# A change to a kernel

A Trainium2 kernel in raw Bass. Each change is traced through the code before it is run; then its result is given, and at the end why.

## The inputs

From the reference program:

~~~python
kernel_name = 'mk_seq_postln_d1_jaxref_r4_e1f632'
~~~

The reference program's inputs, by name, type and shape:

~~~text
L0_attn_X: float32 [8, 1024, 256]
L0_attn_W_Q: float32 [256, 256]
L0_attn_W_K: float32 [256, 256]
L0_attn_W_V: float32 [256, 256]
L0_ffn_w_gate: float32 [704, 256]
L0_ffn_w_up: float32 [704, 256]
L0_ffn_w_down: float32 [256, 704]
~~~

## The kernel

This version passes the check below. Parts that the changes do not touch are left out, as marked.

~~~python
from contextlib import ExitStack
import concourse.bass as bass
from concourse import mybir
F32 = mybir.dt.float32
F32R = mybir.dt.float32r
ALU = mybir.AluOpType
ACT = mybir.ActivationFunctionType
AX_X = mybir.AxisListType.X
NB = 8
L = 1024
D = 256
F = 704
P = 128
QB = 16
NT = L // P
TILES = NB * NT
DH = D // P
CW = 512
FC = 6
FP = FC * P
FH = F // 2
LAST = F - (FC - 1) * P
GAMMA = 0.9
EPS = 1e-5
DTW = 2 * L - P
MAGIC = 2.0 ** 22
SUBNORMAL = 1.5
FLOOR = SUBNORMAL * MAGIC
TIES_DOWN = 1.0 + 2.0 ** -22
MIN_SCALE = 1e-12
LAG = 5
OPEN = 3
WARM = 34
BLOCKS = 5
LAST_TILE = TILES - 1
SPLIT = (384, 320)
SPLIT_AT = (0, 384)
PARTS = 3
PART = (240, 240, 224)
PART_AT = (0, 240, 480)
def half_of(b):
    return (b + 1) % 2
def live(i):
    return 0 <= i < TILES
def wait(eng, sem, value):
    if value > 0:
        eng.wait_ge(sem, value)
def rotation(s):
    b, j = divmod(s, NT)
    if j == 0 and b < NB:
        return 0, 2 * b + 1
    if b < NB - 1 and j in (2, 4, 6):
        return {2: (1, 2 * b + 2), 4: (0, 2 * b + 2), 6: (1, 2 * b + 3)}[j]
    return None
def rotation_count(which, c):
    return 4 * (c // 2) + 2 * (c % 2) + (1 - which) - 3
def values_chunk(s):
    b, j = divmod(s, NT)
    return {3: 2 * b + 2, 7: 2 * b + 3}.get(j) if b < NB - 1 else None
def split_chunk(s):
    b, j = divmod(s, NT)
    return {1: 2 * b + 2, 5: 2 * b + 3}.get(j) if b < NB - 1 else None
def rotation_is_urgent(s):
    return s % NT == NT - 1
def build(nc, x, xt, wq, wk, wv, wg, wu, wd, decay, rope, ident_in, out):
    x_chunks = xt.rearrange("q (a p) n -> q p a n", p=P)
    x_tiles = x.rearrange("b (n p) d -> (b n) p d", p=P)
    out_tiles = out.rearrange("b (n p) d -> (b n) p d", p=P)
    with ExitStack() as ctx:
        def sb(name, shape, dt=F32):
            return ctx.enter_context(nc.sbuf_tensor(name, shape, dt))
        def sb_before(name, shape):
            with nc.sbuf_tensor(name, shape, F32) as t:
                return t
        def ps(name, shape):
            return ctx.enter_context(nc.psum_tensor(name, shape, F32))
        def sem(name):
            return ctx.enter_context(nc.semaphore(name))
        wqkv_h = sb("wqkv_h", [P, DH, 3 * D], F32R)
        wqkv_l = sb("wqkv_l", [P, DH, 3 * D], F32R)
        wgu_h = sb("wgu_h", [P, DH, 2, F], F32R)
        wgu_l = sb("wgu_l", [P, DH, 2, F], F32R)
        wd_h = sb("wd_h", [P, FC, D], F32R)
        wd_l = sb("wd_l", [P, FC, D], F32R)
        w_first = sb_before("first_gate_up", [P, 2, 2, 2 * D])
        k_h = sb("k_h", [P, 2 * DH * L], F32R)
        w_last = sb_before("last_gate_up", [P, 2, 2 * D])
        k_l = sb("k_l", [P, 2 * DH * L], F32R)
        w_down = sb_before("first_down", [P, 2, FP])
        v_h = sb("v_h", [P, 2 * NT * D], F32R)
        rope_first = sb_before("first_rope", [P, 4, CW])
        v_l = sb("v_l", [P, 2 * NT * D], F32R)
        q_h = sb("q_h", [P, 2, DH, CW], F32R)
        q_l = sb("q_l", [P, 2, DH, CW], F32R)
        xt_h = sb("xt_h", [P, DH, CW], F32R)
        xt_l = sb("xt_l", [P, DH, CW], F32R)
        pt_h = sb("pt_h", [P, NT, P], F32R)
        pt_l = sb("pt_l", [P, NT, P], F32R)
        xqt_h = sb("xqt_h", [P, DH, P], F32R)
        xqt_l = sb("xqt_l", [P, DH, P], F32R)
        ht_h = sb("ht_h", [P, FC, P], F32R)
        ht_l = sb("ht_l", [P, FC - 1, P], F32R)
        ident = sb("ident_sb", [P, P])
        decay_t = sb("decay_t", [P, DTW])
        rope_t = sb("rope_t", [P, 4, CW])
        xin = sb("xin", [P, DH, CW])
        xres = sb("xres", [P, D])
        prob = sb("prob", [P, L])
        rot_a = sb("rot_a", [P, 2, CW])
        rot_b = sb("rot_b", [P, 2, CW])
        x1 = sb("x1", [P, 4, D])
        xv = sb("xv", [P, D])
        th = sb("th", [P, F])
        h = sb("h", [P, 2, FP])
        r2 = sb("r2", [P, D])
        yout = sb("yout", [P, D])
        nmax = sb("nmax", [P, 2])
        esum = sb("esum", [P, 2])
        rinv = sb("rinv", [P, 1])
        nm1 = sb("nm1", [P, 1])
        sq1 = sb("sq1", [P, 1])
        ve1 = sb("ve1", [P, 1])
        rs1 = sb("rs1", [P, 1])
        nm2 = sb("nm2", [P, 1])
        sq2 = sb("sq2", [P, 1])
        ve2 = sb("ve2", [P, 1])
        rs2 = sb("rs2", [P, 1])
        nb2 = sb("nb2", [P, 1])
        xsc = sb("xsc", [P, 3, D // QB])
        hsc = sb("hsc", [P, 3, F // QB])
        mhalf = sb("mhalf", [P, 1])
        ps_s = ps("ps_s", [P, 2, CW])
        ps_t = ps("ps_t", [P, 2, 4, P])
        ps_g = ps("ps_g", [P, 2, CW])
        ps_oy = ps("ps_oy", [P, 2, CW])
        ps_o = ps_oy[:, 0]
        ps_y = ps_oy[:, 1]
        r1 = ps_o[:, 0:D]
        r1_scratch = ps_o[:, D:2 * D]
        he = ps_t[:].rearrange("p a b n -> p (a b n)")[:, 0:F]
        xin_in = sem("xin_in")
        xres_in = sem("xres_in")
        rope_in = sem("rope_in")
        ident_arrived = sem("ident_arrived")
        decay_arrived = sem("decay_arrived")
        wqkv_arrived = [sem("wk_arrived"), sem("wq_arrived"), sem("wv_arrived")]
        w_arrived = [sem("w_arrived%d" % n) for n in range(4)]
        first_x_arrived = [sem("first_x_arrived%d" % c) for c in range(2)]
        first_rope_arrived = [sem("first_rope_arrived%d" % n) for n in range(2)]
        first_p_done = [sem("first_%s_done" % n) for n in ("k0", "q0", "k1", "v0", "v1")]
        first_xh_done = [sem("first_xh_done%d" % c) for c in range(2)]
        first_xl_done = [sem("first_xl_done%d" % c) for c in range(2)]
        first_mul_done = [sem("first_mul_done%d" % r) for r in range(3)]
        first_rot_done = [sem("first_rot_done%d" % r) for r in range(3)]
        first_kqh_done = [sem("first_kqh_done%d" % r) for r in range(3)]
        first_kql_done = [sem("first_kql_done%d" % r) for r in range(3)]
        first_vh_done = [sem("first_vh_done%d" % c) for c in range(2)]
        warm_set = sem("warm_set")
        minus_ident_set = sem("minus_ident_set")
        first_vrest_done = [sem("first_vrest_done%d" % c) for c in range(2)]
        first_vl_done = [sem("first_vl_done%d" % c) for c in range(2)]
        out_stored = sem("out_stored")
        s_done = sem("s_done")
        pt_done = sem("pt_done")
        o_done = sem("o_done")
        xqt_done = sem("xqt_done")
        gu_done = sem("gu_done")
        ht_done = sem("ht_done")
        y_done = sem("y_done")
        k_done = sem("k_done")
        q_done = sem("q_done")
        v_done = sem("v_done")
        wt_done = sem("wt_done")
        exp_done = sem("exp_done")
        pth_done = sem("pth_done")
        xqth_done = sem("xqth_done")
        hth_done = sem("hth_done")
        xth_done = sem("xth_done")
        tanh_done = sem("tanh_done")
        kqh_done = sem("kqh_done")
        vh_done = sem("vh_done")
        habs_done = sem("habs_done")
        xabs_done = sem("xabs_done")
        wqkvh_done = sem("wqkvh_done")
        wth_done = sem("wth_done")
        max_done = sem("max_done")
        ptl_done = sem("ptl_done")
        rinv_done = sem("rinv_done")
        r1_done = sem("r1_done")
        nm1_done = sem("nm1_done")
        sq1_done = sem("sq1_done")
        ve1_done = sem("ve1_done")
        x1_done = sem("x1_done")
        xmax_done = sem("xmax_done")
        xscale_done = sem("xscale_done")
        xinv_done = sem("xinv_done")
        xshift_done = sem("xshift_done")
        xgrid_done = sem("xgrid_done")
        xqtl_done = sem("xqtl_done")
        silu_done = sem("silu_done")
        h_done = sem("h_done")
        hmax_done = sem("hmax_done")
        hscale_done = sem("hscale_done")
        hinv_done = sem("hinv_done")
        nm2_done = sem("nm2_done")
        sq2_done = sem("sq2_done")
        nb2_done = sem("nb2_done")
        wabs_done = sem("wabs_done")
        wmax_done = sem("wmax_done")
        wscale_done = sem("wscale_done")
        winv_done = sem("winv_done")
        wpad_set = sem("wpad_set")
        wcopy_done = sem("wcopy_done")
        wshift_done = sem("wshift_done")
        wgrid_done = sem("wgrid_done")
        hshift_done = sem("hshift_done")
        htl_done = sem("htl_done")
        r2_done = sem("r2_done")
        ve2_done = sem("ve2_done")
        y2_done = sem("y2_done")
        xtl_done = sem("xtl_done")
        vl_done = sem("vl_done")
        rotmul_done = sem("rotmul_done")
        wqkvl_done = sem("wqkvl_done")
        wtl_done = sem("wtl_done")
        wquant_done = sem("wquant_done")
# ... lines 227 to 263 left out
        def x_magnitude_at(i):
            if i == LAST_TILE:
                return ps_o[:, D:2 * D]
            return ps_s[:, 0, 0:D] if i == LAST_TILE - 1 else ps_y[:, D:2 * D]
        def xqt_at(i):
            return x_magnitude_at(i).rearrange("p (h n) -> p h n", h=DH)
        def gate_up_at(i, r):
            bank = ps_s[:, 1] if r == 2 and i == LAST_TILE - 1 else ps_g[:, r % 2]
            return bank[:, 0:2 * PART[r]].rearrange("p (g n) -> p g n", g=2)
        def last_gate_up_at(r):
            return (ps_g, ps_s)[r][:, :, 0:SPLIT[r]]
        def part(r):
            return slice(PART_AT[r], PART_AT[r] + PART[r])
        last_y = ps_g[:, 1, 0:D]
        last_out = rot_b[:, 0, 0:D]
        last_moments = (rot_b[:, 1, 0:6], rot_b[:, 1, 8:14])
# ... lines 280 to 285 left out
        last_h = [h[:, LAST_TILE % 2, SPLIT_AT[r]:SPLIT_AT[r] + SPLIT[r]] for r in range(2)]
        last_he = (ps_o[:, 0:SPLIT[0]], ps_g[:, 0, 0:SPLIT[1]])
        last_ht_h = xt_h[:].rearrange("p a n -> p (a n)")[:, 0:FP].rearrange("p (c n) -> p c n", c=FC)
        last_ht_l = xt_l[:].rearrange("p a n -> p (a n)")[:, 0:FP].rearrange("p (c n) -> p c n", c=FC)
# ... lines 290 to 293 left out
        first_w_at = (slice(D, 2 * D), slice(0, D), slice(2 * D, 3 * D))
        ps_t_pair = ps_t[:].rearrange("p a b n -> p a (b n)")
        first_bank = (ps_g[:], ps_s[:], ps_t_pair)
        first_cos = (rot_a[:], h[:, :, 0:CW], prob[:].rearrange("p (a n) -> p a n", a=2))
        first_sin = (rot_b[:], ps_s[:], ps_t_pair)
        first_table = (rope_first[:, 2:4], rope_first[:, 0:2], rope_t[:, 2:4])
        first_v_bank = (ps_g[:], ps_t_pair)
        minus_ident = ht_h[:, 0, :]
        warm = ht_h[:, 1:3, :].rearrange("p a n -> p (a n)")
        def first_turned(t, r, a):
            if r == 1:
                return t[:, 0, a]
            at = half_of(0) * (DH * L) + a * L + (CW if r == 2 else 0)
            return t[:, at:at + CW]
        WG = FC + 3
        w_units = "p (u n) -> p u n"
        w_scale_buffers = (r2, yout, xv, hsc, r2)
        def w_values(m):
            if m == 2:
                return w_last[:]
            return w_first[:, m] if m < 2 else w_down[:, :, (m - 3) * FH:(m - 2) * FH]
        def w_magnitude(m):
            return ps_oy[:, :, 0:CW if m < 3 else FH]
        def w_scale(m, which):
            n = (CW if m < 3 else FH) // QB
            t = w_scale_buffers[m][:]
            if m == 3:
                t = t.rearrange("p a n -> p (a n)")
            return t[:, which * 2 * n:(which + 1) * 2 * n]
        def w_max(m):
            n = 2 * (CW if m < 3 else FH) // QB
            return ps_oy[:, 0, 0:n] if m == 2 else ps_t_pair[:, m % 3, 0:n]
        def w_blocks(t):
            return t.rearrange("p u (n k) -> p u n k", k=QB)
        def w_spread(m, which):
            n = (CW if m < 3 else FH) // QB
            return w_scale(m, which).rearrange(w_units, u=2).unsqueeze(3).to_broadcast([P, 2, n, QB])
        def w_bank(g):
            return ps_g[:, g % 2].rearrange("p (a n) -> p a n", a=4)
        @block.sync
        def _(sp):
            def load_gate_up(m):
                for g, w in enumerate((wg, wu)):
                    sp.dma_start(w_values(m)[:, :, g * D:(g + 1) * D],
                                 w[2 * m * P:2 * (m + 1) * P, :].rearrange("(u p) d -> p u d", p=P))\
                        .then_inc(w_arrived[m], 16)
            def load_last_gate_up():
                for g, w in enumerate((wg, wu)):
                    sp.dma_start(w_values(2)[:, 0, g * D:(g + 1) * D], w[4 * P:5 * P, :]).then_inc(w_arrived[2], 16)
                    sp.dma_start(w_values(2)[0:LAST, 1, g * D:(g + 1) * D], w[5 * P:F, :]).then_inc(w_arrived[2], 16)
            def load_projection(n):
                sp.dma_start(first_w[n].rearrange("p (a n) -> p a n", a=DH),
                             (wk, wq, wv)[n].rearrange("(a p) n -> p a n", p=P)).then_inc(wqkv_arrived[n], 16)
# ... lines 347 to 358 left out
            def step(s):
                b, j = divmod(s, NT)
                if live(s):
                    wait(sp, r1_done, s)
                    sp.dma_start(xres[:], x_tiles[s]).then_inc(xres_in, 16)
                if j in (0, 2) and b < NB - 1:
                    c = 2 * b + 2 + j // 2
                    if c == 2:
                        sp.wait_ge(first_xl_done[0], 1)
                    else:
                        sp.wait_ge(xtl_done, c - 2)
                    sp.dma_start(xin[:], x_chunks[c]).then_inc(xin_in, 16)
                if j in (1, 5) and b < NB - 1:
                    sp.wait_ge(rotmul_done, 8 * b + (2 if j == 1 else 6))
                    sp.dma_start(rope_t[:], rope[j // 4]).then_inc(rope_in, 16)
                i = s - LAG
                if live(i) and i < LAST_TILE:
                    wait(sp, y2_done, i + 1)
                    sp.dma_start(out_tiles[i], yout[:]).then_inc(out_stored, 16)
            for s in range(TILES + LAG):
                step(s)
            sp.wait_ge(last_out_done, 1)
            sp.dma_start(out_tiles[LAST_TILE], last_out).then_inc(out_stored, 16)
            sp.wait_ge(out_stored, 16 * TILES)
        @block.tensor
        def _(pe):
            def product(dst, terms, last_inc, start=True, stop=True):
                n = len(terms)
                for i, (a_h, a_l, b_h, b_l) in enumerate(terms):
                    pe.matmul(dst, a_h, b_h, start=(start and i == 0), stop=False)
                    pe.matmul(dst, a_h, b_l, start=False, stop=False)
                    mm = pe.matmul(dst, a_l, b_h, start=False, stop=(stop and i == n - 1))
                if last_inc is not None:
                    mm.then_inc(last_inc, 1)
            def transposes(dst, sources, done):
                for i, src in enumerate(sources):
                    r = src.shape[0]
                    mm = pe.transpose(dst[:, i, 0:r], src, ident[0:r, 0:r])
                mm.then_inc(done, 1)
            def project(which, bank, xs, done):
                for m in range(2):
                    cols = slice(which * D + m * P, which * D + (m + 1) * P)
                    product(bank[:, m, :],
                            [(wqkv_h[:, a, cols], wqkv_l[:, a, cols], xs[0][:, a, :], xs[1][:, a, :])
                             for a in range(DH)], done if m == 1 else None)
            def values(bank, xs, done):
                for n in range(4):
                    rows = slice(n * P, (n + 1) * P)
                    product(bank[:, n // 2, (n % 2) * D:(n % 2 + 1) * D],
                            [(xs[0][:, a, rows], xs[1][:, a, rows], wqkv_h[:, a, 2 * D:], wqkv_l[:, a, 2 * D:])
                             for a in range(DH)], done if n % 2 else None)
            def first_values(c):
                bank, xs = first_v_bank[c], first_xt[c]
                for n in range(4):
                    rows = slice(n * P, (n + 1) * P)
                    product(bank[:, n // 2, (n % 2) * D:(n % 2 + 1) * D],
                            [(xs[0][:, a, rows], xs[1][:, a, rows], wqkv_h[:, a, 2 * D:], wqkv_l[:, a, 2 * D:])
                             for a in range(DH)], first_p_done[3 + c] if n % 2 else None, start=n % 2 == 0, stop=n % 2 == 1)
            def first_values_rest(c):
                pe.wait_ge(minus_ident_set, 1)
                pe.wait_ge(first_vh_done[c], 1)
                at = half_of(0) * (NT * D) + c * 4 * D
                for n in range(2):
                    mm = pe.matmul(first_v_bank[c][:, n, :], minus_ident,
                                   v_h[:, at + 2 * n * D:at + 2 * (n + 1) * D], start=False, stop=True,
                                   skip_group_check=True)
                mm.then_inc(first_vrest_done[c], 1)
            def first_keys():
                bank, xs = first_bank[0], first_xt[0]
                cols = [slice(D + m * P, D + (m + 1) * P) for m in range(2)]
                pe.wait_ge(wqkvh_done, 1)
                pe.wait_ge(first_xh_done[0], 1)
                for m in range(2):
                    for a in range(DH):
                        pe.matmul(bank[:, m, :], wqkv_h[:, a, cols[m]], xs[0][:, a, :], start=a == 0, stop=False)
                pe.wait_ge(first_xl_done[0], 1)
                for m in range(2):
                    for a in range(DH):
                        pe.matmul(bank[:, m, :], wqkv_h[:, a, cols[m]], xs[1][:, a, :], start=False, stop=False)
                pe.wait_ge(wqkvl_done, 1)
                for m in range(2):
                    for a in range(DH):
                        mm = pe.matmul(bank[:, m, :], wqkv_l[:, a, cols[m]], xs[0][:, a, :], start=False,
                                       stop=a == DH - 1)
                mm.then_inc(first_p_done[0], 1)
            def weight_transposes(g):
                if g < FC:
                    pe.wait_ge(wquant_done, g // 2 + 1)
                    r = LAST if g == FC - 1 else P
                    sources = [w_values(g // 2)[0:r, g % 2, n * P:(n + 1) * P] for n in range(4)]
                else:
                    pe.wait_ge(wquant_done, BLOCKS)
                    sources = [w_down[:, u, c * P:(c + 1) * P] for c in (2 * (g - FC), 2 * (g - FC) + 1)
                               for u in range(2)]
                if g < 2:
                    pe.wait_ge(first_vl_done[0], 1)
                else:
                    pe.wait_ge(wtl_done, g - 1)
                if g in (2, 3):
                    pe.wait_ge(rotmul_done, 2)
                transposes(w_bank(g), sources, wt_done)
            def scores(i, kc):
                if live(i):
                    b, j = divmod(i, NT)
                    if i == 0 and kc == 0:
                        pe.wait_ge(first_kql_done[0], 2)
                        pe.wait_ge(first_kql_done[1], 2)
                    if i == 0 and kc == 1:
                        pe.wait_ge(first_kql_done[2], 2)
                    wait(pe, kql_done, 4 * b - (1 - kc) if j < 4 else 4 * b + 1)
                    wait(pe, exp_done, i)
                    def key(t, a):
                        at = half_of(b) * (DH * L) + a * L + kc * CW
                        return t[:, at:at + CW]
                    cols = slice((j % 4) * P, (j % 4 + 1) * P)
                    product(ps_s[:, kc, :],
                            [(q_h[:, j // 4, a, cols], q_l[:, j // 4, a, cols], key(k_h, a), key(k_l, a))
                             for a in range(DH)], s_done if kc == 1 else None)
            def prob_transposes(i, g):
                if live(i):
                    wait(pe, decayed, 2 * i + g + 1)
                    wait(pe, htl_done, 2 * (i - 3) + g + 1)
                    if i == 0:
                        pe.wait_ge(first_vl_done[1], 1)
                    transposes(ps_t[:, g], [prob[:, n * P:(n + 1) * P] for n in range(4 * g, 4 * g + 4)], pt_done)
            def over_keys(i, tiles):
                def val(t, n):
                    at = half_of(i // NT) * (NT * D) + n * D
                    return t[:, at:at + D]
                return [(pt_h[:, n, :], pt_l[:, n, :], val(v_h, n), val(v_l, n)) for n in tiles]
            def values_product_first(i):
                if live(i):
                    wait(pe, ptl_done, 2 * i + 1)
                    wait(pe, vl_done, 2 * (i // NT))
                    wait(pe, x1_done, i)
# ... lines 494 to 497 left out
            def values_product_second(i):
                if live(i):
                    wait(pe, ptl_done, 2 * i + 2)
                    product(ps_o[:, 0:D], over_keys(i, range(NT // 2, NT)), o_done, start=False)
            def x1_transposes(i):
                if live(i):
                    wait(pe, xq_done, i + 1)
                    transposes(xqt_at(i), [xv[:, a * P:(a + 1) * P] for a in range(DH)], xqt_done)
# ... lines 506 to 512 left out
                    else:
                        wait(pe, h_done, PARTS * i)
                    if i == 0:
                        pe.wait_ge(wtl_done, FC)
                    product(gate_up_at(i, r),
                            [(xqt_h[:, a, :], xqt_l[:, a, :], wgu_h[:, a, :, part(r)], wgu_l[:, a, :, part(r)])
                             for a in range(DH)], gu_done)
            def h_transposes(i, g):
                if live(i):
                    wait(pe, hq_done, 2 * i + g + 1)
                    if g == 0 and live(i + 2):
                        wait(pe, ptl_done, 2 * (i + 2) + 2)
                    transposes(ps_t[:, g], [h[:, i % 2, n * P:(n + 1) * P] for n in ((0, 1, 2, 3), (4, 5))[g]],
                               ht_done)
            def down(i):
                if live(i):
                    wait(pe, htl_done, 2 * i + 2)
                    wait(pe, r2_done, i)
                    if i + 2 < LAST_TILE - 1:
                        wait(pe, xqtl_done, i + 3)
                    if i == 0:
                        pe.wait_ge(wtl_done, WG)
                    product(ps_y[:, 0:D], [(ht_h[:, n, :], ht_l[:, n, :], wd_h[:, n, :], wd_l[:, n, :])
                                           for n in range(FC - 1)], None, stop=False)
                    pe.matmul(ps_y[:, 0:D], ht_h[:, FC - 1, :], wd_h[:, FC - 1, :], start=False, stop=False)
                    mm = pe.matmul(ps_y[:, 0:D], ht_h[:, FC - 1, :], wd_l[:, FC - 1, :], start=False, stop=True)
                    if i == LAST_TILE - 3:
                        mm = unused_products(ps_y[:, D:2 * D], 18)
                    mm.then_inc(y_done, 1)
            def unused_products(dst, n):
                for _ in range(n):
                    mm = pe.matmul(dst, wd_h[:, 0, 0:P], wd_h[:, 1, :], start=True, stop=True)
                return mm
            def last_gate_up(r):
                wait(pe, xqtl_done, TILES)
                wait(pe, h_done, PARTS * LAST_TILE - 1 + r)
                for g in range(2):
                    cols = slice(SPLIT_AT[r], SPLIT_AT[r] + SPLIT[r])
                    product(last_gate_up_at(r)[:, g],
                            [(xqt_h[:, a, :], xqt_l[:, a, :], wgu_h[:, a, g, cols], wgu_l[:, a, g, cols])
                             for a in range(DH)], last_gu_done if g == 1 else None)
            def last_h_transposes(r):
                pe.wait_ge(last_hq_done, r + 1)
                wait(pe, htl_done, 2 * LAST_TILE)
                transposes(ps_t[:, r], [h[:, LAST_TILE % 2, n * P:(n + 1) * P] for n in range(3 * r, 3 * r + 3)],
                           last_ht_done)
            def last_down(r):
                pe.wait_ge(last_htl_done, r + 1)
                if r == 0:
                    product(last_y, [(last_ht_h[:, n, :], last_ht_l[:, n, :], wd_h[:, n, :], wd_l[:, n, :])
                                     for n in range(3)], None, stop=False)
                else:
                    product(last_y, [(last_ht_h[:, n, :], last_ht_l[:, n, :], wd_h[:, n, :], wd_l[:, n, :])
                                     for n in range(3, FC - 1)], None, start=False, stop=False)
                    pe.matmul(last_y, last_ht_h[:, FC - 1, :], wd_h[:, FC - 1, :], start=False, stop=False)
                    pe.matmul(last_y, last_ht_h[:, FC - 1, :], wd_l[:, FC - 1, :], start=False, stop=True)\
                        .then_inc(last_y_done, 1)
            def project_next(which, c):
                if c == 1:
                    pe.wait_ge(first_xl_done[1], 1)
                else:
                    pe.wait_ge(xtl_done, c - 1)
                project(which, ps_g, (xt_h, xt_l), k_done if which else q_done)
            def values_next(c):
                pe.wait_ge(xtl_done, c - 1)
                values(ps_g, (xt_h, xt_l), v_done)
            pe.wait_ge(warm_set, 1)
            for n in range(WARM):
                mm = pe.matmul(ps_s[:, 0, 0:D], warm[:, 0:P], warm, start=True, stop=True)
            first_keys()
            pe.wait_ge(wqkvl_done, 2)
            project(0, first_bank[1], first_xt[0], first_p_done[1])
            pe.wait_ge(first_xl_done[1], 1)
            pe.wait_ge(wscale_done, 2)
            project(1, first_bank[2], first_xt[1], first_p_done[2])
            pe.wait_ge(wqkvl_done, 3)
            pe.wait_ge(first_mul_done[0], 2)
            first_values(0)
            first_values_rest(0)
            pe.wait_ge(ident_arrived, 16)
            weight_transposes(0)
            weight_transposes(1)
            scores(0, 0)
            pe.wait_ge(first_rot_done[2], 2)
            pe.wait_ge(wscale_done, BLOCKS)
            first_values(1)
            scores(0, 1)
            pe.wait_ge(wtl_done, 2)
            project_next(0, 1)
            first_values_rest(1)
            scores(1, 0)
            prob_transposes(0, 0)
            scores(1, 1)
            weight_transposes(2)
            weight_transposes(3)
            prob_transposes(0, 1)
            values_product_first(0)
            weight_transposes(4)
            values_product_second(0)
            weight_transposes(5)
            weight_transposes(6)
            scores(2, 0)
            weight_transposes(7)
            prob_transposes(1, 0)
            weight_transposes(8)
            scores(2, 1)
            prob_transposes(1, 1)
            pe.wait_ge(wtl_done, WG)
            project_next(1, 2)
            values_product_first(1)
            x1_transposes(0)
            values_product_second(1)
            pe.wait_ge(rotmul_done, 4)
            gate_up(0, 0)
            gate_up(0, 1)
            gate_up(0, 2)
            def step(s):
                now, prev, gu, dn, fin = (s - lag for lag in range(5))
                rot, c_v = rotation(s), values_chunk(s)
                def projection():
                    wait(pe, h_done, PARTS * (dn + 1))
                    if rot is not None:
                        project_next(*rot)
                    if c_v is not None:
                        values_next(c_v)
                if rot is not None:
                    scores(now, 0)
                    prob_transposes(prev, 0)
                    prob_transposes(prev, 1)
                    projection()
                    values_product_first(prev)
                    x1_transposes(gu)
                    values_product_second(prev)
                    scores(now, 1)
                    wait(pe, rotmul_done, 2 * rotation_count(*rot) + 2)
                    gate_up(gu, 0)
                    down(fin)
                    h_transposes(dn, 0)
                    h_transposes(dn, 1)
                    gate_up(gu, 1)
                    gate_up(gu, 2)
                elif c_v is not None and rotation_is_urgent(s):
                    prob_transposes(prev, 0)
                    scores(now, 0)
                    prob_transposes(prev, 1)
                    projection()
                    x1_transposes(gu)
# ... lines 660 to 746 left out
            pe.wait_ge(last_h_done, 1)
            unused_products(ps_g[:, 1, D:2 * D], 18)
            down(last - 1)
            last_h_transposes(0)
# ... lines 751 to 754 left out
        def _(act):
            def first_weight_high(n):
                act.wait_ge(wqkv_arrived[n], 16)
                act.copy(wqkv_h[:, :, first_w_at[n]], first_w[n].rearrange("p (a n) -> p a n", a=DH))\
                    .then_inc(wqkvh_done, 1)
            def first_x_high(c):
                act.wait_ge(first_x_arrived[c], 32 if c == 0 else 16)
                nc.scalar.copy(first_xt[c][0], first_x[c]).then_inc(first_xh_done[c], 1)
            def first_rotated_high(r, a):
                act.wait_ge(first_rot_done[r], a + 1)
                nc.scalar.copy(first_turned(q_h if r == 1 else k_h, r, a), first_cos[r][:, a, :])\
                    .then_inc(first_kqh_done[r], 1)
            def first_values_high(c):
                act.wait_ge(first_p_done[3 + c], 2)
                at = half_of(0) * (NT * D) + c * 4 * D
                nc.scalar.copy(v_h[:, at:at + 4 * D], first_v_bank[c].rearrange("p a n -> p (a n)"))\
                    .then_inc(first_vh_done[c], 1)
            def first_values_low(c):
                act.wait_ge(first_vrest_done[c], 1)
                at = half_of(0) * (NT * D) + c * 4 * D
                nc.scalar.copy(v_l[:, at:at + 4 * D], first_v_bank[c].rearrange("p a n -> p (a n)"))\
                    .then_inc(first_vl_done[c], 1)
            def set_minus_ident():
                act.wait_ge(ident_arrived, 16)
                nc.scalar.mul(minus_ident, ident[:], -1.0).then_inc(minus_ident_set, 1)
# ... lines 780 to 785 left out
            def weight_high(g):
                act.wait_ge(wt_done, g + 1)
                if g < FC:
                    r = LAST if g == FC - 1 else P
                    dst = wgu_h[:, :, :, g * P:g * P + r].rearrange("p a g n -> p g a n")
                    src = w_bank(g).rearrange("p (g a) n -> p g a n", g=2)[:, :, :, 0:r]
                else:
                    m = g - FC
                    dst = wd_h[:, 2 * m:2 * m + 2, :].rearrange("p c (a n) -> p c a n", a=2)
                    src = w_bank(g).rearrange("p (c a) n -> p c a n", c=2)
                nc.scalar.copy(dst, src).then_inc(wth_done, 1)
            def new_x_high(c):
                act.wait_ge(q_done, c - 1)
# ... lines 799 to 813 left out
            def new_values_high(c, i):
                wait(act, o_done, NT * (c // 2 - 1))
                wait(act, v_done, 2 * (c - 2) + i + 1)
                at = half_of(c // 2) * (NT * D) + ((c % 2) * 4 + 2 * i) * D
                nc.scalar.copy(v_h[:, at:at + 2 * D], ps_g[:, i, :]).then_inc(vh_done, 1)
            def tanh(i, r):
                if live(i):
# ... lines 821 to 826 left out
            def probs_high(i, g):
                if live(i):
                    wait(act, o_done, i)
                    wait(act, pt_done, 2 * i + g + 1)
                    nc.scalar.copy(pt_h[:, 4 * g:4 * g + 4, :], ps_t[:, g]).then_inc(pth_done, 1)
# ... lines 832 to 851 left out
            def x1_high(i):
                if live(i):
                    wait(act, xqt_done, i + 1)
                    wait(act, gu_done, PARTS * i)
                    nc.scalar.copy(xqt_h[:], xqt_at(i)).then_inc(xqth_done, 1)
            def exponential(i):
                if live(i):
# ... lines 859 to 861 left out
                    if i == 0:
                        act.wait_ge(first_kql_done[2], 2)
                    nc.scalar.activation(prob[:], ps_s[:].rearrange("p a n -> p (a n)"), ACT.Exp,
                                         bias=nmax[:, i % 2:i % 2 + 1], scale=1.0,
                                         accum_out=esum[:, i % 2:i % 2 + 1]).then_inc(exp_done, 1)
# ... lines 867 to 885 left out
            def r2_squares(i):
                if live(i):
                    wait(act, nm2_done, i + 1)
                    nc.scalar.activation(yout[:], r2[:], ACT.Square, bias=nm2[:, 0:1],
                                         accum_out=sq2[:]).then_inc(sq2_done, 1)
# ... lines 891 to 902 left out
            def last_tanh(r):
                act.wait_ge(last_gu_done, r + 1)
                nc.scalar.activation(last_th[r], last_gate_up_at(r)[:, 0], ACT.Tanh, scale=0.5)\
                    .then_inc(last_tanh_done, 1)
# ... lines 907 to 913 left out
            def last_h_high(r):
                act.wait_ge(last_ht_done, r + 1)
                nc.scalar.copy(last_ht_h[:, 3 * r:3 * r + 3, :], ps_t[:, r, 0:3]).then_inc(last_hth_done, 1)
# ... lines 917 to 1094 left out
            r2_mean(last - 4)
            r2_squares(last - 4)
            h_magnitude(last - 2)
            x_magnitude(last)
            tanh(last - 1, 0)
            tanh(last - 1, 1)
            tanh(last - 1, 2)
            output(last - 4)
            x1_high(last)
            h_high(last - 2, 0)
            h_high(last - 2, 1)
            last_tanh(0)
            h_magnitude(last - 1)
            r2_mean(last - 3)
            r2_squares(last - 3)
            last_tanh(1)
            output(last - 3)
            h_high(last - 1, 0)
            h_high(last - 1, 1)
            r2_mean(last - 2)
            last_h_magnitude(0)
            r2_squares(last - 2)
            last_h_magnitude(1)
            output(last - 2)
            last_h_high(0)
            r2_mean(last - 1)
            last_h_high(1)
            r2_squares(last - 1)
            output(last - 1)
        @block.vector
        def _(dve):
            tt = nc.vector.tensor_tensor
            stt = nc.vector.scalar_tensor_tensor
            def blocks(t):
                return t.rearrange("p (n k) -> p n k", k=QB)
            def first_weight_low(n):
                dve.wait_ge(wqkvh_done, n + 1)
                tt(wqkv_l[:, :, first_w_at[n]], first_w[n].rearrange("p (a n) -> p a n", a=DH),
                   wqkv_h[:, :, first_w_at[n]].bitcast(F32), ALU.subtract).then_inc(wqkvl_done, 1)
            def first_x_low():
                dve.wait_ge(first_xh_done[0], 1)
                tt(first_xt[0][1], first_x[0], first_xt[0][0].bitcast(F32), ALU.subtract)\
                    .then_inc(first_xl_done[0], 1)
            def first_multiply(r, i):
                if i == 0 and r < 2:
                    dve.wait_ge(first_rope_arrived[r], 16)
                if i == 0 and r == 2:
                    dve.wait_ge(rope_in, 16)
                    dve.wait_ge(wqkvl_done, 2)
                dve.wait_ge(first_p_done[r], 1)
                if i == 1:
                    dve.wait_ge(first_mul_done[r], 1)
                tab = first_table[r][:, i, :].unsqueeze(1).to_broadcast([P, 2, CW])
                tt((first_cos, first_sin)[i][r], first_bank[r], tab, ALU.mult).then_inc(first_mul_done[r], 1)
            def first_turn(r, a):
                dve.wait_ge(first_mul_done[r], 2)
                tt(first_cos[r][:, a, :], first_cos[r][:, a, :], first_sin[r][:, 1 - a, :],
                   ALU.add if a else ALU.subtract).then_inc(first_rot_done[r], 1)
            def weight_max(m):
                dve.wait_ge(w_arrived[min(m, 3)], (32, 32, 64, 16, 16)[m])
                if m == 2:
                    dve.wait_ge(wpad_set, 1)
                    dve.wait_ge(wgrid_done, 1)
                if m >= 3:
                    dve.wait_ge(first_rot_done[2], 2)
                if m == 4:
                    dve.wait_ge(wquant_done, 1)
                nc.vector.tensor_reduce(w_max(m).rearrange(w_units, u=2), w_blocks(w_values(m)), AX_X, ALU.max,
                                        apply_absolute_value=True).then_inc(wmax_done, 1)
            def weight_scales(m):
                dve.wait_ge(wmax_done, m + 1)
                nc.vector.tensor_scalar(w_scale(m, 1), w_max(m), TIES_DOWN / 6.0, MIN_SCALE, ALU.mult, ALU.max)
                nc.vector.tensor_scalar(w_scale(m, 0), w_max(m), 1.0 / (6.0 * TIES_DOWN), MIN_SCALE / TIES_DOWN,
                                        ALU.mult, ALU.max).then_inc(wscale_done, 1)
            def weight_reciprocals(m):
                dve.wait_ge(wscale_done, m + 1)
                nc.vector.reciprocal(w_scale(m, 1), w_scale(m, 1)).then_inc(winv_done, 1)
            def weight_shift(m):
                dve.wait_ge(wabs_done, m + 1)
                stt(out=w_values(m), in0=w_magnitude(m), scalar=FLOOR, in1=w_values(m), op0=ALU.max,
                    op1=ALU.add).then_inc(wshift_done, 1)
            def weight_grid(m):
                dve.wait_ge(wshift_done, m + 1)
                stt(out=w_values(m), in0=w_magnitude(m), scalar=FLOOR, in1=w_values(m), op0=ALU.max,
                    op1=ALU.subtract).then_inc(wgrid_done, 1)
            def weight_low(g):
                dve.wait_ge(wth_done, g + 1)
                if g < FC:
                    r = LAST if g == FC - 1 else P
                    dst = wgu_l[:, :, :, g * P:g * P + r].rearrange("p a g n -> p g a n")
                    hi = wgu_h[:, :, :, g * P:g * P + r].rearrange("p a g n -> p g a n")
                    src = w_bank(g).rearrange("p (g a) n -> p g a n", g=2)[:, :, :, 0:r]
                else:
                    m = g - FC
                    dst = wd_l[:, 2 * m:2 * m + 2, :].rearrange("p c (a n) -> p c a n", a=2)
                    hi = wd_h[:, 2 * m:2 * m + 2, :].rearrange("p c (a n) -> p c a n", a=2)
                    src = w_bank(g).rearrange("p (c a) n -> p c a n", c=2)
                tt(dst, src, hi.bitcast(F32), ALU.subtract).then_inc(wtl_done, 1)
            def rot_mul(which, c, i):
                n = rotation_count(which, c)
                if i == 0:
                    dve.wait_ge(rope_in, 16 * c)
                    dve.wait_ge(k_done if which else q_done, c - 1 if which else c)
                    wait(dve, kql_done, n)
                    if n == 0:
                        dve.wait_ge(first_kql_done[0], 2)
                tab = rope_t[:, 2 * which + i, :].unsqueeze(1).to_broadcast([P, 2, CW])
                tt((rot_a, rot_b)[i][:], ps_g[:], tab, ALU.mult).then_inc(rotmul_done, 1)
            def v_low(c, i):
                wait(dve, vh_done, 2 * (c - 2) + i + 1)
                at = half_of(c // 2) * (NT * D) + ((c % 2) * 4 + 2 * i) * D
                ins = tt(v_l[:, at:at + 2 * D], ps_g[:, i, :], v_h[:, at:at + 2 * D].bitcast(F32), ALU.subtract)
                if i == 1:
                    ins.then_inc(vl_done, 1)
            def block_max(src, sc, done):
                nc.vector.tensor_reduce(sc[:, 2, :], blocks(src), AX_X, ALU.max,
                                        apply_absolute_value=True).then_inc(done, 1)
            def block_scales(sc, done):
                nc.vector.tensor_scalar(sc[:, 0, :], sc[:, 2, :], TIES_DOWN / 6.0, MIN_SCALE * TIES_DOWN, ALU.mult,
                                        ALU.max).then_inc(done, 1)
            def reciprocals(sc, done):
                nc.vector.reciprocal(sc[:, 1, :], sc[:, 0, :]).then_inc(done, 1)
            def gated(i, r):
                if live(i):
                    wait(dve, tanh_done, PARTS * i + r + 1)
                    stt(out=th[:, part(r)], in0=th[:, part(r)], scalar=1.0, in1=gate_up_at(i, r)[:, 0],
                        op0=ALU.add, op1=ALU.mult).then_inc(silu_done, 1)
            def silu(i, r):
                if live(i):
                    wait(dve, silu_done, PARTS * i + r + 1)
                    wait(dve, ht_done, 2 * i - 2)
                    if i < 2:
                        dve.wait_ge(first_kql_done[1], 2)
                    stt(out=h[:, i % 2, part(r)], in0=th[:, part(r)], scalar=0.5,
                        in1=gate_up_at(i, r)[:, 1], op0=ALU.mult, op1=ALU.mult).then_inc(h_done, 1)
# ... lines 1230 to 1236 left out
            def h_scales(i):
                if live(i):
                    wait(dve, hmax_done, i + 1)
                    block_scales(hsc, hscale_done)
            def h_reciprocals(i):
                if live(i):
                    wait(dve, hscale_done, i + 1)
                    reciprocals(hsc, hinv_done)
            def h_shift(i):
                if live(i):
                    hv = h[:, i % 2, 0:F]
                    wait(dve, habs_done, i + 1)
                    stt(out=hv, in0=he, scalar=FLOOR, in1=hv, op0=ALU.max, op1=ALU.add).then_inc(hshift_done, 1)
            def h_grid(i):
                if live(i):
                    hv = h[:, i % 2, 0:F]
                    wait(dve, hshift_done, i + 1)
                    stt(out=hv, in0=he, scalar=FLOOR, in1=hv, op0=ALU.max, op1=ALU.subtract).then_inc(hgrid_done, 1)
# ... lines 1255 to 1264 left out
            def probs_low(i, g):
                if live(i):
                    wait(dve, pth_done, 2 * i + g + 1)
                    tt(pt_l[:, 4 * g:4 * g + 4, :], ps_t[:, g], pt_h[:, 4 * g:4 * g + 4, :].bitcast(F32),
                       ALU.subtract).then_inc(ptl_done, 1)
            def x_shift(i):
                if live(i):
                    wait(dve, xabs_done, i + 1)
                    stt(out=xv[:], in0=x_magnitude_at(i), scalar=FLOOR, in1=xv[:], op0=ALU.max,
                        op1=ALU.add).then_inc(xshift_done, 1)
            def x_grid(i):
                if live(i):
                    wait(dve, xshift_done, i + 1)
                    stt(out=xv[:], in0=x_magnitude_at(i), scalar=FLOOR, in1=xv[:], op0=ALU.max, op1=ALU.subtract)\
                        .then_inc(xgrid_done, 1)
            def xqt_low(i):
                if live(i):
                    wait(dve, xqth_done, i + 1)
                    tt(xqt_l[:], xqt_at(i), xqt_h[:].bitcast(F32), ALU.subtract).then_inc(xqtl_done, 1)
# ... lines 1284 to 1289 left out
            def row_max(i):
                if live(i):
                    wait(dve, s_done, i + 1)
                    wait(dve, exp_done, i - 1)
                    nc.vector.tensor_reduce(nmax[:, i % 2:i % 2 + 1], ps_s[:].rearrange("p a n -> p (a n)"), AX_X,
                                            ALU.max, negate=True).then_inc(max_done, 1)
            def first_residual(i):
                if live(i):
# ... lines 1298 to 1302 left out
            def first_norm(i):
                if live(i):
                    wait(dve, rs1_done, i + 1)
                    nc.vector.tensor_scalar(x1[:, i % 4, :], r1, nm1[:, 0:1], rs1[:, 0:1],
                                            ALU.add, ALU.mult).then_inc(x1_done, 1)
            def second_residual(i):
                if live(i):
                    wait(dve, y_done, i + 1)
                    wait(dve, y2_done, i)
                    tt(r2[:], ps_y[:, 0:D], x1[:, i % 4, :], ALU.add).then_inc(r2_done, 1)
            def x_max(i):
                if live(i):
                    wait(dve, x1_done, i + 1)
                    wait(dve, xq_done, i)
                    block_max(x1[:, i % 4, :], xsc, xmax_done)
            def x_scales(i):
                if live(i):
                    wait(dve, xmax_done, i + 1)
                    block_scales(xsc, xscale_done)
            def x_reciprocals(i):
                if live(i):
                    wait(dve, xscale_done, i + 1)
                    reciprocals(xsc, xinv_done)
            def last_moments_of(n, src, done):
                dve.wait_ge(done[0], done[1])
                nc.vector.bn_stats(last_moments[n], src).then_inc(last_stats_done, 1)
                dve.wait_ge(last_stats_done, n + 1)
                nc.vector.bn_aggr(last_mean[n], last_moments[n]).then_inc(last_mean_done, 1)
            def last_first_norm():
                dve.wait_ge(last_rs_done, 1)
                nc.vector.tensor_scalar(x1[:, LAST_TILE % 4, :], r1, last_mean[0][:, 0:1], last_rs[0],
                                        ALU.subtract, ALU.mult).then_inc(x1_done, 1)
# ... lines 1335 to 1366 left out
            def last_second_residual():
                dve.wait_ge(last_y_done, 1)
                wait(dve, y2_done, LAST_TILE)
                tt(r2[:], last_y, x1[:, LAST_TILE % 4, :], ALU.add).then_inc(last_r2_done, 1)
            def last_output():
                dve.wait_ge(last_rs_done, 2)
                nc.vector.tensor_scalar(last_out, r2[:], last_mean[1][:, 0:1], last_rs[1],
                                        ALU.subtract, ALU.mult).then_inc(last_out_done, 1)
            nc.vector.memset(warm.bitcast(F32), 1.0).then_inc(warm_set, 1)
            first_x_low()
            first_weight_low(0)
# ... lines 1378 to 1681 left out
        def _(pool):
            tt = nc.gpsimd.tensor_tensor
            def blocks(t):
                return t.rearrange("p (n k) -> p n k", k=QB)
            def first_x_low():
                pool.wait_ge(first_xh_done[1], 1)
                tt(first_xt[1][1], first_x[1], first_xt[1][0].bitcast(F32), ALU.subtract)\
                    .then_inc(first_xl_done[1], 1)
            def first_turn(a):
                pool.wait_ge(first_mul_done[0], 2)
                tt(first_cos[0][:, a, :], first_cos[0][:, a, :], first_sin[0][:, 1 - a, :],
                   ALU.add if a else ALU.subtract).then_inc(first_rot_done[0], 1)
            def first_rotated_low(r, a):
                pool.wait_ge(first_kqh_done[r], a + 1)
                tt(first_turned(q_l if r == 1 else k_l, r, a), first_cos[r][:, a, :],
                   first_turned(q_h if r == 1 else k_h, r, a).bitcast(F32), ALU.subtract)\
                    .then_inc(first_kql_done[r], 1)
            def weight_units(m):
                pool.wait_ge(winv_done, m + 1)
                v = w_values(m)
                tt(w_blocks(v), w_blocks(v), w_spread(m, 1), ALU.mult).then_inc(wn_done, 1)
            def weight_values(m):
# ... lines 1704 to 1711 left out
                tt(w_blocks(v), w_blocks(v), w_spread(m, 0), ALU.mult).then_inc(wquant_done, 1)
            def times_scale(dst, src, sc, which, first=0):
                n, at = src.shape[1] // QB, first // QB
                return tt(blocks(dst), blocks(src), sc[:, which, at:at + n].unsqueeze(2).to_broadcast([P, n, QB]),
                          ALU.mult)
            def rotate(which, c, a):
                wait(pool, rotmul_done, 2 * rotation_count(which, c) + 2)
                tt(rot_a[:, a, :], rot_a[:, a, :], rot_b[:, 1 - a, :], ALU.add if a else ALU.subtract)\
                    .then_inc(rot_done, 1)
# ... lines 1721 to 1729 left out
            def new_x_low(c):
                wait(pool, xth_done, c - 1)
                tt(xt_l[:], xin[:], xt_h[:].bitcast(F32), ALU.subtract).then_inc(xtl_done, 1)
            def h_units(i):
                if live(i):
                    hv = h[:, i % 2, 0:F]
                    wait(pool, hinv_done, i + 1)
                    times_scale(hv, hv, hsc, 1).then_inc(hn_done, 1)
            def h_copied(i):
                if live(i):
                    wait(pool, hgrid_done, i + 1)
                    h_row = h[:, i % 2, :]
                    times_scale(h_row[:, F:FP], h_row[:, F - LAST:F], hsc, 0, F - LAST).then_inc(hcopy_done, 1)
# ... lines 1743 to 1749 left out
            def x_quantised(i):
                if live(i):
                    wait(pool, xgrid_done, i + 1)
                    times_scale(xv[:], xv[:], xsc, 0).then_inc(xq_done, 1)
# ... lines 1754 to 1760 left out
            def r1_variance(i):
                if live(i):
                    wait(pool, sq1_done, i + 1)
                    wait(pool, rs1_done, i)
                    nc.gpsimd.tensor_scalar(ve1[:], sq1[:], 1.0 / D, EPS, ALU.mult, ALU.add).then_inc(ve1_done, 1)
            def r1_inverse(i):
                if live(i):
                    wait(pool, ve1_done, i + 1)
                    wait(pool, x1_done, i)
                    tt(rs1[:], ve1[:], mhalf[:], ALU.pow).then_inc(rs1_done, 1)
            def r2_variance(i):
                if live(i):
                    wait(pool, sq2_done, i + 1)
                    wait(pool, rs2_done, i)
                    nc.gpsimd.tensor_scalar(ve2[:], sq2[:], 1.0 / D, EPS, ALU.mult, ALU.add).then_inc(ve2_done, 1)
            def r2_inverse(i):
                if live(i):
                    wait(pool, ve2_done, i + 1)
                    wait(pool, y2_done, i)
                    tt(rs2[:], ve2[:], mhalf[:], ALU.pow).then_inc(rs2_done, 1)
            def r2_shift(i):
                if live(i):
                    wait(pool, rs2_done, i + 1)
                    tt(nb2[:], nm2[:], rs2[:], ALU.mult).then_inc(nb2_done, 1)
# ... lines 1785 to 1795 left out
            def last_h_units(r):
                pool.wait_ge(last_hinv_done, r + 1)
                times_scale(last_h[r], last_h[r], last_scales[r], 1).then_inc(last_hn_done, 1)
# ... lines 1799 to 1997 left out
    return decay, np.ascontiguousarray(rope), np.eye(P, dtype=f)
def kernel(L0_attn_X, L0_attn_W_Q, L0_attn_W_K, L0_attn_W_V, L0_ffn_w_gate, L0_ffn_w_up, L0_ffn_w_down):
# ... lines 2000 to 2002 left out
    def even_then_odd(w):
        w = np.asarray(w)
        return np.ascontiguousarray(np.concatenate([w[:, 0::2], w[:, 1::2]], axis=1))
# ... lines 2006 to 2020 left out
    args = [nc.dram_tensor(n, a.shape, mybir.dt.from_np(a.dtype), kind="ExternalInput").ap()
            for n, a in arrays.items()]
    out = nc.dram_tensor("out", arrays["x"].shape, F32, kind="ExternalOutput").ap()
# ... lines 2024 to 2027 left out
~~~

## The check

Each version is built for the chip and then run in the instruction-level simulator with its race detector on. The run must end, and the outputs must be finite and agree with the reference within bounds. A version can fail by a data race, a semaphore race, a deadlock, NaN or inf, wrong values, a read of memory that it has not written, or a refusal by the build. The simulator fills memory that was never written with NaN and refuses most reads of bytes that still belong to an earlier tile.

## Change 1, to the kernel above

~~~diff
--- before.py
+++ after.py
@@ -31,6 +31,8 @@
 LAG = 5
 OPEN = 3
 WARM = 34
+WARM_KEYS = (12, 16)
+WARM_VALUES = 5
 BLOCKS = 5
 LAST_TILE = TILES - 1
 SPLIT = (384, 320)
@@ -156,6 +158,7 @@
         first_kql_done = [sem("first_kql_done%d" % r) for r in range(3)]
         first_vh_done = [sem("first_vh_done%d" % c) for c in range(2)]
         warm_set = sem("warm_set")
+        unread_done = sem("unread_done")
         minus_ident_set = sem("minus_ident_set")
         first_vrest_done = [sem("first_vrest_done%d" % c) for c in range(2)]
         first_vl_done = [sem("first_vl_done%d" % c) for c in range(2)]
@@ -423,6 +426,10 @@
                                    v_h[:, at + 2 * n * D:at + 2 * (n + 1) * D], start=False, stop=True,
                                    skip_group_check=True)
                 mm.then_inc(first_vrest_done[c], 1)
+            def unread_products(dst, n):
+                for _ in range(n):
+                    mm = pe.matmul(dst, warm[:, 0:P], warm, start=True, stop=True)
+                return mm
             def first_keys():
                 bank, xs = first_bank[0], first_xt[0]
                 cols = [slice(D + m * P, D + (m + 1) * P) for m in range(2)]
@@ -577,18 +584,23 @@
                 pe.wait_ge(xtl_done, c - 1)
                 values(ps_g, (xt_h, xt_l), v_done)
             pe.wait_ge(warm_set, 1)
-            for n in range(WARM):
-                mm = pe.matmul(ps_s[:, 0, 0:D], warm[:, 0:P], warm, start=True, stop=True)
+            unread_products(ps_s[:, 0, 0:D], WARM)
             first_keys()
             pe.wait_ge(wqkvl_done, 2)
             project(0, first_bank[1], first_xt[0], first_p_done[1])
+            unread_products(ps_t_pair[:, 1, 0:D], WARM_KEYS[0]).then_inc(unread_done, 1)
+            pe.wait_ge(first_mul_done[0], 2)
+            unread_products(ps_g[:, 0, 0:D], WARM_KEYS[1])
             pe.wait_ge(first_xl_done[1], 1)
             pe.wait_ge(wscale_done, 2)
             project(1, first_bank[2], first_xt[1], first_p_done[2])
             pe.wait_ge(wqkvl_done, 3)
             pe.wait_ge(first_mul_done[0], 2)
             first_values(0)
+            pe.wait_ge(first_rot_done[1], 2)
+            unread_products(ps_s[:, 0, 0:D], WARM_VALUES)
             first_values_rest(0)
+            unread_products(ps_s[:, 0, 0:D], WARM_VALUES)
             pe.wait_ge(ident_arrived, 16)
             weight_transposes(0)
             weight_transposes(1)
@@ -1159,6 +1171,8 @@
                     dve.wait_ge(first_rot_done[2], 2)
                 if m == 4:
                     dve.wait_ge(wquant_done, 1)
+                if m == 1:
+                    dve.wait_ge(unread_done, 1)
                 nc.vector.tensor_reduce(w_max(m).rearrange(w_units, u=2), w_blocks(w_values(m)), AX_X, ALU.max,
                                         apply_absolute_value=True).then_inc(wmax_done, 1)
             def weight_scales(m):
~~~

### Trace

1. The diff, hunk by hunk.
 - Two constants: `WARM_KEYS = (12, 16)` and `WARM_VALUES = 5`.
 - One new semaphore, `unread_done`.
 - A PE helper, `unread_products(dst, n)`, reading `warm` and writing `dst` with `start=True, stop=True`, returning the last matmul.
 - The PE main stream: the warm loop becomes a helper call into `ps_s[:, 0, 0:D]`. After `project(0, ...)` come 12 products into `ps_t_pair[:, 1, 0:D]` with `unread_done` +1, a wait on `first_mul_done[0]`, and 16 products into `ps_g[:, 0, 0:D]`. Around `first_values_rest(0)` come a wait on `first_rot_done[1]` and two batches of 5 into `ps_s[:, 0, 0:D]`.
 - DVE: `weight_max(1)` waits for `unread_done` 1.

2. Helper operands. `warm` is `ht_h[:, 1:3, :]` flattened, so [128, 256] F32R. `warm[:, 0:P]` is a 128-column stationary operand and the moving width is 256. The output is [128, 256] fp32, 1024 bytes, inside one 2 KiB bank. These are the operands of the removed loop, so the 34 first products are unchanged. `mm` is bound because every n is positive, and `.then_inc` sits on a real matmul. The Trainium skill (PSUM page) requires a completion increment to ride on the producing engine instruction, and here it does.

3. Is `warm` still all ones at the later reads? The writer is `memset(warm.bitcast(F32), 1.0).then_inc(warm_set, 1)`, and PE waits `warm_set` 1 before the first batch. The `minus_ident` copy goes to `ht_h[:, 0, :]`, a different chunk. The ordinary use of `ht_h` is as the stationary operand of `down`, fed by h of tile 0. That h cannot exist before `gate_up(0, 0)`, which PE issues well after the last new batch, so ACT's refill is ordered behind these reads through `gu_done`, `h_done` and `ht_done`. The definitions of `first_w`, `first_x` and `first_xt` are left out; no printed line places one over `ht_h[:, 1:3]`.

4. Batch into `ps_t_pair[:, 1]`. Who uses ps_t bank 1 this early? `w_max(m)` gives `ps_t_pair[:, m % 3]`: m=0 is bank 0, m=1 bank 1, m=2 goes to ps_oy, m=3 bank 0, m=4 bank 1. Thus `weight_max(0)` on DVE may run beside the 12 products, but in another bank, which does not collide. `weight_max(1)` writes bank 1, columns 0 to 63, right where the products write. The line that orders them is `dve.wait_ge(unread_done, 1)` before the `tensor_reduce`. The increment rides on the 12th matmul, and the tensor-engine page of the Trainium skill states that matmuls complete in program order, so all 12 have landed. `weight_scales(1)` follows `wmax_done` 2. `weight_max(4)` waits `first_rot_done[2]` 2, after the later projection into this bank.

5. Then PE overwrites bank 1 with `project(1, first_bank[2], ...)`. It still waits `wscale_done` 2, which the second `tensor_scalar` of `weight_scales(1)` raises, after `weight_max(1)`. Its `start` clears the bits the unread products left, so no ones are accumulated into keys.

6. Could the new cross wait close a cycle? `unread_done` rises after `first_keys()`, `wqkvl_done` 2 and `project(0)`. PE needs from DVE `warm_set`, `first_xl_done[0]`, `wqkvl_done` 1 and 2; from ACT, the high copies. DVE needs `unread_done` only at `weight_max(1)`. A cycle exists only if `weight_max(1)` is issued ahead of `first_weight_low(1)` on DVE. The printed start is memset, `first_x_low()`, `first_weight_low(0)`; the rest of the order is left out, so this cannot be closed from a printed line. The increment does precede PE's new wait on `first_mul_done[0]` and the waits on `first_xl_done[1]` and `wscale_done` 2, so none of those feeds back into it.

7. Batch into `ps_g[:, 0]`. The previous content is the first keys, read by `first_multiply(0, 0)` and `(0, 1)`: both read `first_bank[0]`, that is `ps_g[:]`, and write rot_a and rot_b. Each raises `first_mul_done[0]`, and the second waits for the first. PE waits for 2, so both reads are complete. Pool's `first_turn` reads only rot_a and rot_b. The same wait stands later, before `first_values(0)`; the added one comes ahead of `project(1)`. Does `first_multiply(0, ...)` need anything past that point? It waits `first_rope_arrived[0]` and `first_p_done[0]`, both independent of `project(1)`. `first_multiply(2)` would need `first_p_done[2]`, but placing it ahead of r=0 on DVE is not shown anywhere.

8. Does the garbage leak into V? `first_values(0)` has `start=n % 2 == 0`: n=0 clears bank 0 entirely and overwrites columns 0 to 255; n=1 without start finds clear bits in 256 to 511 and overwrites. n=2 does the same for bank 1. The 256 columns of ones-products vanish on the first `start`. PE order makes the sequence sound.

9. Batches into `ps_s[:, 0]`. ps_s holds the first queries, then `first_sin[1] = ps_s[:]`. Readers of that are `first_turn(1, a)` for a=0 and 1, taking `first_sin[1][:, 1 - a, :]`. Bank 0 is read at a=1. The new `pe.wait_ge(first_rot_done[1], 2)` requires both, and `first_turn` itself waits `first_mul_done[1]` 2, so the multiplies that read and write ps_s are finished as well. ACT's `first_rotated_high(1, a)` reads `first_cos[1]`, which is `h[:, :, 0:CW]`, in SBUF. No reader of ps_s remains.

10. Accumulation across the second batch: `first_values_rest(0)` accumulates with `start=False` into ps_g, while the 5 products clear bits only in ps_s bank 0. The bits of ps_g set by `first_values(0)` survive. The 5 products after it touch ps_s again; `scores(0, 0)` later begins with `start=True` on the same bank, and `row_max(0)` waits `s_done` 1, raised by the kc=1 product after both.

11. Could waiting `first_rot_done[1]` this early hang? Formerly PE met it at the latest through `first_kql_done[1]` 2 in `scores(0, 0)`, after two weight transposes. The turn needs `first_p_done[1]`, `first_rope_arrived[1]` and DVE's own multiplies. A hang would need DVE to issue something like `weight_low(0)`, or a step behind `first_vrest_done[0]` on ACT, before `first_turn(1, 1)`. The relevant issue order is left out. The printed waits of the turn and multiplies themselves depend on nothing PE issues after the new wait.

12. Semaphores: `unread_done` has one increment and one waiter at 1. `first_mul_done[0]` and `first_rot_done[1]` are waited at their full count of 2, so no partial increment can satisfy them. One semaphore is added, and no SBUF or PSUM is allocated.

13. Weighing. Each borrowed bank is guarded on both sides, and each next real group begins with a clearing start. The riskiest new access is the 12-product write into ps_t bank 1, closed by `dve.wait_ge(unread_done, 1)` in `weight_max`. What remains is a deadlock through the unseen DVE order, in steps 6 and 11, for which no printed line gives a cycle. The forecast is a pass.

Verdict before the run: it passes the check (chance of passing: 83 in 100).

### Result

The version passed the check. It also gave the right result on a Trainium2 chip.

## Why change 1 passed

A near version failed with a data race:

~~~text
PsumBankConflict: PSUM bank conflict (core 0): PE WRITE(ps_t) and the earlier DVE WRITE(ps_t) both use PSUM bank 2, partitions 0-31, and nothing orders them: the earlier instruction is DVE instruction #5 and engine PE is only synchronized with DVE instructions through #4.
Prior Instruction I-12021 : DVE TensorReduce wait:S[w_arrived0]>=32 out=[dt.float32@ps_t_set:[[1024, 128], [1, 64]]] in=[dt.float32@first_gate_up_set:[[2048, 128], [16, 64], [1, 16]]] op=AluOpType.max axis=AxisListType.X apply_absolute_value=True  update:S[wmax_done]++1
[cut]
~~~

From that version to this one:

~~~diff
--- before.py
+++ after.py
@@ -32,5 +32,5 @@
 OPEN = 3
 WARM = 34
-WARM_KEYS = 26
+WARM_KEYS = (12, 16)
 WARM_VALUES = 5
 BLOCKS = 5
@@ -159,4 +159,5 @@
         first_vh_done = [sem("first_vh_done%d" % c) for c in range(2)]
         warm_set = sem("warm_set")
+        unread_done = sem("unread_done")
         minus_ident_set = sem("minus_ident_set")
         first_vrest_done = [sem("first_vrest_done%d" % c) for c in range(2)]
@@ -428,5 +429,6 @@
             def unread_products(dst, n):
                 for _ in range(n):
-                    pe.matmul(dst, warm[:, 0:P], warm, start=True, stop=True)
+                    mm = pe.matmul(dst, warm[:, 0:P], warm, start=True, stop=True)
+                return mm
             def first_keys():
                 bank, xs = first_bank[0], first_xt[0]
@@ -587,5 +589,7 @@
             pe.wait_ge(wqkvl_done, 2)
             project(0, first_bank[1], first_xt[0], first_p_done[1])
-            unread_products(ps_t_pair[:, 0, D:2 * D], WARM_KEYS)
+            unread_products(ps_t_pair[:, 1, 0:D], WARM_KEYS[0]).then_inc(unread_done, 1)
+            pe.wait_ge(first_mul_done[0], 2)
+            unread_products(ps_g[:, 0, 0:D], WARM_KEYS[1])
             pe.wait_ge(first_xl_done[1], 1)
             pe.wait_ge(wscale_done, 2)
@@ -1168,4 +1172,6 @@
                 if m == 4:
                     dve.wait_ge(wquant_done, 1)
+                if m == 1:
+                    dve.wait_ge(unread_done, 1)
                 nc.vector.tensor_reduce(w_max(m).rearrange(w_units, u=2), w_blocks(w_values(m)), AX_X, ALU.max,
                                         apply_absolute_value=True).then_inc(wmax_done, 1)
~~~

The place most likely to break was PE's borrowing of a `ps_t` bank while DVE reduces weight blocks. For every m but 2, `w_max(m)` is `ps_t_pair[:, m % 3, 0:n]`, so `weight_max(0)` writes bank 0 of `ps_t` and `weight_max(1)` bank 1.

The near version put 26 products in `ps_t_pair[:, 0, D:2 * D]`. The message names a DVE TensorReduce on `ps_t_set`, fed from `first_gate_up_set` and waiting `w_arrived0`, which is `weight_max(0)`. It writes 64 columns. Those columns are disjoint from the products' 256, yet both use PSUM bank 2, and PE was synchronized with DVE only through #4.

The deciding rule is in the message (same bank, nothing orders them). The PSUM page of the Trainium skill agrees: two engines collide by bank and quadrant, whatever the address.

This version moves 12 products to `ps_t_pair[:, 1, 0:D]`, away from `weight_max(0)`. The next DVE writer of that bank, `weight_max(1)`, is held by `dve.wait_ge(unread_done, 1)`, raised by the last of the 12 matmuls, which the tensor-engine page says complete in program order. The other 16 products go to `ps_g[:, 0, 0:D]`, after `pe.wait_ge(first_mul_done[0], 2)` shows both multiplies have read the keys there.

Afterwards `project(1, first_bank[2], ...)` still waits `wscale_done` 2.

The trace in hindsight. The forecast was right. Step 4 decided it: `weight_max(0)` in the other bank, `weight_max(1)` behind `unread_done`. Step 7 closed the `ps_g` half.

Step 6 overclaims with "A cycle exists only if `weight_max(1)` is issued ahead of `first_weight_low(1)` on DVE". `first_weight_low(1)` also needs `wqkvh_done` 2 from ACT, so an ACT step depending on `weight_max(1)` and placed before `first_weight_high(1)` would close a cycle too.

Steps 6 and 11 left the DVE order open, and step 3 left `first_w` and `first_x` open, on omitted lines. The pass settles that no such cycle or overlap stops the simulated run. The near message, with `weight_max(0)` as DVE #5 after three printed instructions, makes `first_weight_low(1)` likely #4.

To carry over. When filler matmuls borrow a PSUM bank, list every other engine's access to that bank, even at disjoint columns. Check that a wait orders the earlier accesses before the filler and the filler before the next ones, without a cycle.
